# A change to a kernel

A Trainium2 kernel in raw Bass. Each change is traced through the code before it is run; then its result is given, and at the end why.

## The inputs

From the reference program:

~~~python
kernel_name = 'mk_rec_standalone_d1_rec_r8_d6fe87'
~~~

The reference program's inputs, by name, type and shape:

~~~text
r_dense_inputs: float32 [2048, 8]
r_sparse_inputs: int32 [2048, 3]
r_seq_inputs: int32 [2048, 40, 2]
r_item_inputs: int32 [2048, 2]
L0_rec_emb_sparse: float32 [3, 12500, 64]
L0_rec_emb_seq: float32 [2, 12500, 64]
L0_rec_att_W1: float32 [512, 80]
L0_rec_att_b1: float32 [80]
L0_rec_att_W2: float32 [80, 40]
L0_rec_att_b2: float32 [40]
L0_rec_att_Wf: float32 [40, 1]
L0_rec_att_bf: float32 [1]
L0_rec_bn_gamma: float32 [456]
L0_rec_bn_beta: float32 [456]
L0_rec_bn_mean: float32 [456]
L0_rec_bn_var: float32 [456]
L0_rec_ffn_W1: float32 [456, 80]
L0_rec_ffn_b1: float32 [80]
L0_rec_ffn_a1: float32 [80]
L0_rec_ffn_W2: float32 [80, 40]
L0_rec_ffn_b2: float32 [40]
L0_rec_ffn_a2: float32 [40]
L0_rec_out_W: float32 [40, 1]
L0_rec_out_b: float32 [1]
~~~

## The kernel

This version passes the check below. Parts that the changes do not touch are left out, as marked.

~~~python
from contextlib import ExitStack
import concourse.bass as bass
from concourse import mybir
F32 = mybir.dt.float32
I32 = mybir.dt.int32
BF16 = mybir.dt.bfloat16
ALU = mybir.AluOpType
ACT = mybir.ActivationFunctionType
AX = mybir.AxisListType
P = 128
MASKED = -2.0 ** 32 + 1
BN_EPS = 0.001
def build(nc, dense, sparse, seq, item, emb_sparse, emb_seq, att_w1, att_b1, att_w2, att_b2, att_wf, att_bf,
          bn_gamma, bn_beta, bn_mean, bn_var, ffn_w1, ffn_b1, ffn_a1, ffn_w2, ffn_b2, ffn_a2, out_w, out_b, identity, out):
    ROWS, L, NB = seq.shape
    V, E = emb_seq.shape[1:]
    NS, ND = sparse.shape[1], dense.shape[1]
    D = NB * E
    A1, A2 = att_w2.shape
    H1, H2 = ffn_w2.shape
    TILES = ROWS // P
    PAIRS = TILES // 2
    G = 4
    GROUPS = L // G
    N = G * P
    SEQ, NX = L * NB, L * NB + NB
    W = 2 * P
    EARLY = 7
    UP = 64
    MP = 3
    LAST = GROUPS - 1
    SD = L - MP
    MC = MP * P
    MK = MP * NB
    VH = V // 2
    CH = -(-VH // P)
    FULL = VH // CH
# ... lines 38 to 45 stand in the diff
    sparse_table = emb_sparse.rearrange("n v e -> (n v) e")
    USER, ITEM, DENSE = (0, D), (D, D), (2 * D, ND)
    SPARSE_A, SPARSE_B = (2 * D + ND, 2 * E), (2 * D + ND + 2 * E, (NS - 2) * E)
    CHUNKS = [USER, ITEM, DENSE, SPARSE_A, SPARSE_B]
    ctx = ExitStack()
    with ctx:
        def sb(name, shape, dt=F32):
            return ctx.enter_context(nc.sbuf_tensor(name, shape, dt))
        def ps(name):
            return ctx.enter_context(nc.psum_tensor(name, [P, 512], F32))
        def sem(name):
            return ctx.enter_context(nc.semaphore(name))
        raw = sb("raw", [P, TILES + 1, NX], I32)
        raw_sparse = sb("raw_sparse", [P, TILES, NS], I32)
        idx_sparse = sb("idx_sparse", [P, TILES, NS], I32)
        wrap = sb("wrap", [P, NX])
        table_start = sb("table_start", [P, NX])
        idx = [sb(f"idx{h}", [P, NX], I32) for h in range(2)]
# ... lines 64 to 74 stand in the diff
        lane = sb("lane", [P, 1], I32)
        lane_key = sb("lane_key", [P, 1])
# ... lines 77 to 108 left out
        hist_t = sb("hist_t", [P, 2, N])
        prod_t = sb("prod_t", [P, 2, N])
        hidden1 = sb("hidden1", [A1, 2, N])
        hidden2 = pool[:, spare:spare + N // 2]
# ... lines 113 to 118 stand in the diff
        item_part = sb("item_part", [A1, P])
        logit = sb("logit", [P, L])
# ... lines 121 to 129 left out
        early_sum, odd_sum, user = (pool[:, spare + N // 2 + i * D:spare + N // 2 + (i + 1) * D] for i in range(3))
        x = [sb(f"x{h}", [P, 3, P]) for h in range(2)]
        part = sb("part", [H1, P + ROWS])
        x_sparse = pool[:, 0:2 * W].rearrange("p (k w) -> p k w", k=2)
# ... lines 134 to 140 stand in the diff
        sums = ps("sums")
        grown = [ps(f"grown{n}") for n in range(NB)]
        pre2, logits = mid[:, 0:N // 2], mid[:, N // 2:N // 2 + L]
        even_acc, odd_acc = sums[:, 0:D], sums[:, D:2 * D]
        idx_loaded = sem("idx_loaded")
        idx_rest_loaded = sem("idx_rest_loaded")
# ... lines 147 to 188 left out
        sum_step = sem("sum_step")
        user_step = sem("user_step")
# ... lines 191 to 198 stand in the diff
        piece_ready = sem("piece_ready")
        key_step = sem("key_step")
        keys_ready = sem("keys_ready")
        keys_turned = sem("keys_turned")
        keys_copied = sem("keys_copied")
        keys_stored = sem("keys_stored")
        keys_landed = [sem(f"keys_landed{h}") for h in range(2)]
        lanes_ready = sem("lanes_ready")
        rel_ready = sem("rel_ready")
        rel_used = sem("rel_used")
        hot_ready = sem("hot_ready")
        hot_used = sem("hot_used")
        grown_done = sem("grown_done")
        picked_ready = sem("picked_ready")
        rows_turned = sem("rows_turned")
        rows_copied = sem("rows_copied")
# ... lines 215 to 229 left out
        def wait(eng, semaphore, count):
            eng.wait_ge(semaphore, count)
            eng.nop(nofuse=True)
        block = ctx.enter_context(nc.Block())
        @block.sync
        def _(sp):
            seq_t = seq.rearrange("(t p) l n -> p t (l n)", p=P)
            item_tiles = item.rearrange("(t p) n -> p t n", p=P)
            sparse_tiles = sparse.rearrange("(t p) n -> p t n", p=P)
            with nc.allow_non_contiguous_dma(reason="short index rows and vectors by partition"):
# ... lines 240 to 245 stand in the diff
                sp.dma_start(w2[:, 0:A2], att_w2).then_inc(att_weights_loaded, 16)
                for half in range(2):
                    rows = slice(UP * half, UP * half + A2)
                    sp.dma_start(b2[rows, :], att_b2.rearrange("(p o) -> p o", o=1)).then_inc(att_weights_loaded, 16)
# ... lines 250 to 258 stand in the diff
                    for v, vector in enumerate((bn_gamma, bn_beta, bn_mean, bn_var)):
                        sp.dma_start(bn[0:k, v, c:c + 1], vector[first:first + k].rearrange("(p o) -> p o", o=1))\
                            .then_inc(ffn_weights_loaded, 16)
                for tile, vector in ((fb1, ffn_b1), (fa1, ffn_a1), (fb2, ffn_b2), (fa2, ffn_a2), (ob, out_b)):
# ... lines 263 to 276 stand in the diff
                    load_keys(half, pair * 2 + (half + 2))
            sp.wait_ge(picked_ready, TILES - 1)
            load_keys(0, TILES)
            sp.wait_ge(score_ready, PAIRS)
            sp.dma_start(out.rearrange("r o -> o r"), score[:, :]).then_inc(stored, 16)
            sp.wait_ge(stored, 16)
# ... lines 283 to 285 left out
        def _(gp):
            def gather(rows, table, index, landed):
                gp.indirect_dma_start(rows, None, table, bass.IndirectOffsetOnAxis(ap=index, axis=0)).then_inc(landed, 16)
            gp.iota(lane[:, :], [[0, 1]], base=0, channel_multiplier=1).then_inc(lane_numbered, 1)
            with gp.Fori(0, PAIRS) as pair:
                for half in range(2):
# ... lines 292 to 297 stand in the diff
                    for g in range(GROUPS):
                        if g == LAST:
                            landed = last_landed[half]
                        elif g == LAST - 1:
                            landed = eighth_landed[half]
                        else:
                            landed = group_landed[g % 2]
# ... lines 305 to 317 left out
        def _(pe):
# ... lines 319 to 324 left out
            for kind in range(2):
                last = nc.tensor.transpose(grown[1][0:(TILES + 1) * MK, kind * P:(kind + 1) * P], key_half[:, kind, :],
                                           ident[:, :])
            last.then_inc(keys_turned, 1)
            pe.wait_ge(fold_ready, 1)
            pe.wait_ge(keys_copied, 1)
            def finish(done, half):
                pe.wait_ge(user_ready, done)
                nc.tensor.transpose(mid[:, 3 * P:4 * P], user[:, :], ident[:, :]).then_inc(user_turned, 1)
                pe.wait_ge(user_copied, done)
                pe.sem_inc(tile_consumed, 1)
                for c in (1, 2, 0):
# ... lines 337 to 343 stand in the diff
                    base = tile * GROUPS
                    def turn_group(g):
                        if g < LAST - 1:
                            pe.wait_ge(group_ready, tile * (LAST - 1) + (g + 1))
                        elif g == LAST - 1:
                            pe.wait_ge(eighth_landed[half], 16 * G * NB * (pair + 1))
                        else:
                            pe.wait_ge(last_landed[half], 16 * NB * (pair + 1))
                        for j in range(1 if g == LAST else G):
                            step = g * G + j
                            last = nc.tensor.transpose(turned[g % 2][:, j * P:(j + 1) * P],
                                                       hist[:, half, step * D:(step + 1) * D], ident[:, :])
                        if g == LAST:
                            pe.wait_ge(picked_ready, tile + 1)
                            for n in range(NB):
# ... lines 359 to 377 stand in the diff
                        pe.wait_ge(group_copied, base + (g + 1))
                        nc.tensor.matmul(pre1[g % 2][0:A1, :], w1_hist[:, :], hist_t[:, g % 2, :], start=True, stop=False)
                        pe.wait_ge(product_ready, base + (g + 1))
                        nc.tensor.matmul(pre1[g % 2][0:A1, :], w1_prod, prod_t[:, g % 2, :], start=False, stop=True)\
                            .then_inc(layer1_done, 1)
                    def layer2(g):
                        pe.wait_ge(hidden1_ready, base + (g + 1))
                        for k in range(2):
                            last = nc.tensor.matmul(pre2[UP * k:UP * (k + 1), :], w2[:, :],
                                                    hidden1[:, g % 2, k * N // 2:(k + 1) * N // 2], start=True, stop=True)
                        last.then_inc(layer2_done, 1)
                    def logits_of(g):
                        pe.wait_ge(hidden2_ready, base + (g + 1))
                        for j in range(2):
# ... lines 392 to 414 stand in the diff
                        if g >= 2:
                            logits_of(g - 2)
                        if g == 1:
# ... lines 418 to 442 stand in the diff
                pe.wait_ge(sparse_landed[p], 2 * 16 * NS)
                for h in range(2):
                    rows = sparse_rows[:, 2 * p + h, :]
                    nc.tensor.transpose(turned[0][:, h * P:(h + 1) * P], rows[:, 0:2 * E], ident[:, :])
                    last = nc.tensor.transpose(turned[0][0:SPARSE_B[1], W + h * P:W + (h + 1) * P], rows[:, 2 * E:NS * E],
                                               ident[:, :])
                last.then_inc(sparse_turned, 1)
# ... lines 450 to 457 left out
            def output(p):
# ... lines 459 to 461 left out
                nc.tensor.matmul(sums[0:1, 0:W], ow[:, :], y2[:, :], start=True, stop=True).then_inc(score_done, 1)
# ... lines 463 to 469 left out
            ffn2(PAIRS - 1)
            output(PAIRS - 1)
# ... lines 472 to 507 stand in the diff
            act.wait_ge(bn_ready, 1)
            def normalised(to, c, region):
# ... lines 510 to 526 stand in the diff
                    base = tile * GROUPS
                    def copy_group(g, slot):
                        act.wait_ge(group_turned, base + (g + 1))
                        nc.scalar.copy(hist_t[:, slot, :], turned[slot][:, :]).then_inc(group_copied, 1)
                    def sigmoid1(g, slot):
                        act.wait_ge(item_added, base + (g + 1))
                        nc.scalar.activation(hidden1[:, slot, :], pre1[slot][0:A1, :], ACT.Sigmoid).then_inc(hidden1_ready, 1)
# ... lines 534 to 550 left out
                    for g in range(2, EARLY - 1):
                        sigmoid2(g - 2)
                        copy_group(g + 1, 1 - g % 2)
                        sigmoid1(g, g % 2)
                    act.wait_ge(keys_landed[1 - half], 32 * (pair + (1 + half)))
# ... lines 556 to 579 stand in the diff
                    nc.scalar.activation(rescale[:, :], neg_max_early[:, :], ACT.Exp, bias=neg_max[:, :], scale=-1.0)
                    nc.scalar.activation(weight[:, EARLY * G:L], logit[:, EARLY * G:L], ACT.Exp, bias=neg_max[:, :],
                                         accum_out=total_late[:, :]).then_inc(weights_ready, 1)
                    act.preload_act_table(ACT.Sigmoid)
            finish(TILES + 1, 1).then_inc(part_ready, 1)
            def copy_sparse(p):
# ... lines 586 to 588 left out
                normalised(x_sparse[0:k, 1, :], 4, turned[0][0:k, W:2 * W]).then_inc(sparse_copied, 1)
# ... lines 590 to 592 left out
            def score_of(p):
                wait(act, score_done, p + 1)
# ... lines 595 to 601 left out
            add_bias2(PAIRS - 1)
            score_of(PAIRS - 1)
# ... lines 604 to 612 stand in the diff
            nc.vector.memset(bn[:, :, :], 1.0)
            nc.vector.memset(raw[:, TILES, :], 0)
            nc.vector.memset(dense_rows[:, TILES, :], 0.0)
            for h in range(2):
                nc.vector.memset(x[h][:, :, :], 0.0)
            dve.sem_inc(softmax_step, 2)
            nc.vector.memset(masked_logit[:, :], MASKED)
            nc.vector.memset(eps[:, :], BN_EPS)
            for n in range(NB):
                last = nc.vector.memset(table_start[:, n:NX:NB], float(n * V))
            last.then_inc(padded, 1)
            dve.wait_ge(padded, 1)
            def row_numbers(tile, half):
                before = tile * 3
                nc.vector.tensor_scalar(wrap[:, :], raw[:, tile, :], 0.0, float(V), ALU.is_lt, ALU.mult).then_inc(idx_step, 1)
                dve.wait_ge(idx_step, before + 1)
                nc.vector.tensor_tensor(wrap[:, :], wrap[:, :], raw[:, tile, :], ALU.add).then_inc(idx_step, 1)
                dve.wait_ge(idx_step, before + 2)
                nc.vector.tensor_scalar(wrap[:, :], wrap[:, :], 0.0, float(V - 1), ALU.max, ALU.min).then_inc(idx_step, 1)
                dve.wait_ge(idx_step, before + 3)
                nc.vector.tensor_tensor(idx[half][:, :], wrap[:, :], table_start[:, :], ALU.add).then_inc(idx_ready, 1)
                nc.vector.tensor_scalar(masked[half][:, :].rearrange("p (g j k) -> p g j k", j=2, k=2),
                                        raw[:, tile, 0:SEQ:NB].rearrange("p (g k j) -> p g j k", k=2, j=2),
# ... lines 636 to 641 stand in the diff
            dve.wait_ge(lane_numbered, 1)
            nc.vector.tensor_scalar(upper[:, :], lane[:, :], float(E), None, ALU.is_ge)
            nc.vector.tensor_scalar(lane_key[:, :], lane[:, :], -float(CH), None, ALU.mult).then_inc(lanes_ready, 1)
            dve.wait_ge(ident_ready, 16)
            nc.vector.tensor_tensor(fold[:, :], ident[:, 0:E], ident[:, E:2 * E], ALU.add).then_inc(fold_ready, 1)
            key_steps = [0]
            def key_done(instruction):
                key_steps[0] += 1
# ... lines 650 to 679 stand in the diff
                steps[0] += 1
                instruction.then_inc(bn_step, 1)
# ... lines 682 to 687 left out
            settled(nc.vector.tensor_tensor(t, t, v, ALU.mult))
            settled(nc.vector.tensor_scalar(t, t, -0.5, 1.5, ALU.mult, ALU.add))
            settled(nc.vector.tensor_tensor(r, r, t, ALU.mult))
# ... lines 691 to 697 stand in the diff
            nc.vector.tensor_tensor(wrap_sparse[:, :, :], wrap_sparse[:, :, :], raw_sparse[:, :, :], ALU.add)\
                .then_inc(sparse_idx_step, 1)
# ... lines 700 to 703 left out
            for n in range(NS):
# ... lines 705 to 721 stand in the diff
                    tile = pair * 2 + half
                    base = tile * GROUPS
                    def product(g, slot):
                        dve.wait_ge(group_copied, base + (g + 1))
                        nc.vector.tensor_tensor(prod_t[:, slot, :].rearrange("p (l b) -> p l b", b=P),
                                                turned[slot][:, :].rearrange("p (l b) -> p l b", b=P),
                                                item_t[:, :].unsqueeze(1).broadcast_to([P, G, P]), ALU.mult)\
                            .then_inc(product_ready, 1)
                    def add_item(g, slot):
                        dve.wait_ge(layer1_done, base + (g + 1))
                        columns = pre1[slot][0:A1, :].rearrange("p (l b) -> p l b", b=P)
                        nc.vector.tensor_tensor(columns, columns, item_part[:, :].unsqueeze(1).broadcast_to([A1, G, P]),
                                                ALU.add).then_inc(item_added, 1)
                    def pick():
                        dve.wait_ge(hot_used, tile * CH + (CH + HOTS))
                        for n in range(NB):
                            last = nc.vector.scalar_tensor_tensor(picked[:, n, :], keys[half][:, 1, n * MC:(n + 1) * MC],
                                                                  upper[:, :], grown[n][:, 0:MC], ALU.is_equal, ALU.mult)
                        last.then_inc(picked_ready, 1)
                    row_numbers(tile + 1, 1 - half)
                    nc.vector.tensor_copy(dense_now[:, 1 - half, :], dense_rows[:, tile + 1, :]).then_inc(dense_ready, 1)
# ... lines 743 to 762 stand in the diff
                        nc.vector.copy_predicated(logit[:, part], masked[half][:, part], masked_logit[:, part])\
# ... lines 764 to 766 left out
                    def add_group(g, begin=(None, None)):
                        for k in range(G):
                            row = hist[:, half, (g * G + k) * D:(g * G + k + 1) * D]
# ... lines 770 to 772 left out
                            if k < 2 and begin[k] == "empty":
                                nc.vector.tensor_scalar(acc, row, by, None, ALU.mult).then_inc(sum_step, 1)
# ... lines 775 to 777 left out
                            else:
                                dve.wait_ge(sum_step, before + (g * G + k - 1))
                                nc.vector.scalar_tensor_tensor(acc, row, by, acc, ALU.mult, ALU.add).then_inc(sum_step, 1)
                    early, late = slice(0, EARLY * G), slice(EARLY * G, L)
                    dve.wait_ge(early_logits_done, tile + 1)
# ... lines 783 to 809 stand in the diff
                    dve.wait_ge(merge_step, tile * 2 + 1)
                    nc.vector.tensor_tensor(neg_max[:, :], neg_max_early[:, :], neg_max_late[:, :], ALU.min).then_inc(max_ready, 1)
                    wait(dve, weights_ready, tile + 1)
                    nc.vector.tensor_scalar(early_sum[:, :], early_sum[:, :], rescale[:, :], None, ALU.mult)\
                        .then_inc(early_sum_step, 1)
                    nc.vector.scalar_tensor_tensor(total[:, :], total_early[:, :], rescale[:, :], total_late[:, :],
                                                   ALU.mult, ALU.add).then_inc(merge_step, 1)
# ... lines 817 to 864 left out
    rows = inputs["r_dense_inputs"].shape[0]
# ... lines 866 to 869 left out
~~~

## The check

Each version is built for the chip and then run in the instruction-level simulator with its race detector on. The run must end, and the outputs must be finite and agree with the reference within bounds. A version can fail by a data race, a semaphore race, a deadlock, NaN or inf, wrong values, a read of memory that it has not written, or a refusal by the build. The simulator fills memory that was never written with NaN and refuses most reads of bytes that still belong to an earlier tile.

## Change 1, to the kernel above

~~~diff
--- before.py
+++ after.py
@@ -38,8 +38,12 @@
     SHORT = VH - FULL * CH
     SPLITS = 3
     HOTS = 14
-    PER = 6
-    assert FULL == P - 1 and 0 < SHORT < CH and (2 * CH) % HOTS == 0 and (EARLY + 1) * PER < CH and V % 2 == 0 and MP == G - 1
+    PER = 5
+    AHEAD = 13
+    RANGES = [(0, 13), (13, 25), (25, 37), (37, 49)]
+    PIECES = len(RANGES) * NB
+    SLOTS = 3
+    assert FULL == P - 1 and 0 < SHORT < CH and (2 * CH) % HOTS == 0 and AHEAD + EARLY * PER + 1 == CH and RANGES[-1][1] == CH and V % 2 == 0 and MP == G - 1
     assert D == P and A2 <= UP and TILES % 2 == 0 and GROUPS % 2 == 0 and EARLY == 7 and GROUPS == 10
     key_rows = nc.dram_tensor("key_rows", (2, (TILES + 1) * MK, P), F32).ap()
     seq_table = emb_seq.rearrange("n v e -> (n v) e")
@@ -64,11 +68,12 @@
         masked = [sb(f"masked{h}", [P, L], I32) for h in range(2)]
         masked_logit = sb("masked_logit", [P, L])
         hist = sb("hist", [P, 2, L * D])
-        stage = sb("stage", [P, 2, CH * E])
         split = [sb(f"split{n}", [P, CH, SPLITS, 2 * E], BF16) for n in range(NB)]
-        hot = stage.rearrange("p s e -> p (s e)").bitcast(BF16)[:, 0:HOTS * NB * MC].rearrange("p (h c) -> p h c", h=HOTS)
-        pool = stage.rearrange("p s e -> p (s e)")
         spare = HOTS * NB * MC // 2
+        pool = sb("pool", [P, spare + N // 2 + 3 * D])
+        hot = pool[:, 0:spare].bitcast(BF16).rearrange("p (h c) -> p h c", h=HOTS)
+        PIECE = RANGES[0][1] * 2 * E
+        staged = [hist[:, 1, k * PIECE:(k + 1) * PIECE].rearrange("p (c e) -> p c e", e=2 * E) for k in range(SLOTS)]
         keys = [sb(f"keys{h}", [P, 2, NB * MC]) for h in range(2)]
         RB, RC = 3, NB * MC // 3
         rel = [sb(f"rel{h}", [P, RB, RC + 8], BF16) for h in range(2)]
@@ -113,6 +118,7 @@
         KEYS = (TILES + 1) * MK
         early_use = prod_t.rearrange("p s n -> p (s n)")
         key_raw = early_use[:, 0:KEYS].rearrange("p (t m) -> p t m", m=MK)
+        key_int = early_use[:, 3 * KEYS + 2 * P:6 * KEYS + 2 * P].bitcast(I32).rearrange("p (k t m) -> p k t m", k=3, m=MK)
         key_half = early_use[:, KEYS:3 * KEYS].rearrange("p (k m) -> p k m", k=2)
         key_t = early_use[0:KEYS, 3 * KEYS:3 * KEYS + 2 * P].rearrange("r (k b) -> r k b", k=2)
         item_t = sb("item_t", [P, P])
@@ -134,7 +140,7 @@
         z1, n1, y1 = (pool[0:H1, (2 + i) * W:(3 + i) * W] for i in range(3))
         z2, n2, y2 = (pool[0:H2, (5 + i) * W:(6 + i) * W] for i in range(3))
         score = pool[0:1, 8 * W:8 * W + ROWS]
-        assert 8 * W + ROWS <= spare and spare + N // 2 + 3 * D <= 2 * CH * E
+        assert 8 * W + ROWS <= spare
         turned = [ps(f"turned{s}") for s in range(2)]
         pre1 = [ps(f"pre1{s}") for s in range(2)]
         mid = ps("mid")
@@ -191,8 +197,9 @@
         user_ready = sem("user_ready")
         sparse_idx_step = sem("sparse_idx_step")
         sparse_idx_ready = sem("sparse_idx_ready")
-        stage_cleared = sem("stage_cleared")
-        table_staged = [sem(f"table_staged{s}") for s in range(2)]
+        table_cleared = sem("table_cleared")
+        piece_landed = [sem(f"piece_landed{k}") for k in range(SLOTS)]
+        seq_rest_loaded = sem("seq_rest_loaded")
         high_ready = sem("high_ready")
         rest_ready = sem("rest_ready")
         middle_ready = sem("middle_ready")
@@ -240,6 +247,7 @@
                 sp.dma_start(raw[:, 0, 0:SEQ], seq_t[:, 0, :]).then_inc(idx_loaded, 16)
                 sp.dma_start(raw[:, 0, SEQ:NX], item_tiles[:, 0, :]).then_inc(idx_loaded, 16)
                 sp.dma_start(ident[:, :], identity).then_inc(ident_ready, 16)
+                sp.dma_start(raw[:, 1:TILES, 0:SEQ], seq_t[:, 1:TILES, :]).then_inc(seq_rest_loaded, 16)
                 sp.dma_start(w1_raw[:, :, :], att_w1.rearrange("(c p) n -> p c n", p=P)).then_inc(att_weights_loaded, 16)
                 sp.dma_start(b1[:, :], att_b1.rearrange("(p o) -> p o", o=1)).then_inc(att_weights_loaded, 16)
                 sp.wait_ge(padded, 1)
@@ -250,9 +258,6 @@
                     sp.dma_start(wf[rows, half:half + 1], att_wf).then_inc(att_weights_loaded, 16)
                 sp.dma_start(bf[:, :], att_bf.rearrange("(p o) -> p o", o=1).broadcast_to([P, 1]))\
                     .then_inc(att_weights_loaded, 16)
-                sp.dma_start(raw[:, 1:TILES, 0:SEQ], seq_t[:, 1:TILES, :]).then_inc(idx_rest_loaded, 16)
-                sp.dma_start(raw[:, 1:TILES, SEQ:NX], item_tiles[:, 1:TILES, :]).then_inc(idx_rest_loaded, 16)
-                sp.dma_start(raw_sparse[:, :, :], sparse_tiles).then_inc(idx_rest_loaded, 16)
                 sp.dma_start(dense_rows[:, 0:TILES, :], dense.rearrange("(t p) n -> p t n", p=P)).then_inc(ffn_weights_loaded, 16)
                 for c, (first, k) in enumerate(CHUNKS):
                     sp.dma_start(fw1[0:k, c, :], ffn_w1[first:first + k, :]).then_inc(ffn_weights_loaded, 16)
@@ -263,14 +268,13 @@
                     sp.dma_start(tile[:, :], vector.rearrange("(p o) -> p o", o=1)).then_inc(ffn_weights_loaded, 16)
                 sp.dma_start(fw2[:, :], ffn_w2).then_inc(ffn_weights_loaded, 16)
                 sp.dma_start(ow[:, :], out_w).then_inc(ffn_weights_loaded, 16)
+                sp.dma_start(raw[:, 1:TILES, SEQ:NX], item_tiles[:, 1:TILES, :]).then_inc(idx_rest_loaded, 16)
+                sp.dma_start(raw_sparse[:, :, :], sparse_tiles).then_inc(idx_rest_loaded, 16)
             def load_keys(half, tile):
                 for kind in range(2):
                     rows = key_rows[kind, bass.ds(tile * MK, MK), :].rearrange("m b -> (m b)")
                     sp.dma_start(keys[half][:, kind, :], rows.unsqueeze(0).broadcast_to([P, MK * P]))\
                         .then_inc(keys_landed[half], 16)
-            sp.wait_ge(keys_stored, 16)
-            load_keys(0, 0)
-            load_keys(1, 1)
             with sp.Fori(0, PAIRS - 1) as pair:
                 for half in range(2):
                     sp.wait_ge(picked_ready, pair * 2 + (half + 1))
@@ -292,6 +296,8 @@
                     tile = pair * 2 + half
                     wait(gp, idx_ready, tile + 1)
                     wait(gp, tile_consumed, tile + 2)
+                    if half == 1:
+                        wait(gp, piece_ready, PIECES)
                     for n in range(NB):
                         gather(items[:, half, n * E:(n + 1) * E], seq_table, idx[half][:, SEQ + n:SEQ + n + 1],
                                items_landed[half])
@@ -337,7 +343,19 @@
                     k = CHUNKS[c][1]
                     last = nc.tensor.matmul(mid[0:H1, 0:P], fw1[0:k, c, :], x[half][0:k, c, :], start=(c == 1), stop=(c == 0))
                 last.then_inc(part_done, 1)
-            pe.wait_ge(piece_ready, 2 * NB)
+            def grow(tile, half, first, end):
+                for c in range(first, end):
+                    slot = (half * CH + c) % HOTS
+                    for r, (begin, _) in enumerate(RANGES):
+                        if c == begin:
+                            pe.wait_ge(piece_ready, NB * (r + 1))
+                    pe.wait_ge(hot_ready, tile * CH + (c + 1))
+                    for n in range(NB):
+                        for k in range(SPLITS):
+                            last = nc.tensor.matmul(grown[n][:, 0:MC], split[n][:, c, k, :], hot[:, slot, n * MC:(n + 1) * MC],
+                                                    start=(c == 0 and k == 0), stop=(c == CH - 1 and k == SPLITS - 1))
+                    last.then_inc(hot_used, 1)
+            grow(0, 0, 0, AHEAD)
             with pe.Fori(0, PAIRS) as pair:
                 for half in range(2):
                     tile = pair * 2 + half
@@ -359,19 +377,9 @@
                                 last = nc.tensor.matmul(turned[g % 2][n * E:(n + 1) * E, P:N], fold[:, :], picked[:, n, :],
                                                         start=True, stop=True)
                         last.then_inc(group_turned, 1)
-                    def grow(first, end):
-                        for c in range(first, end):
-                            slot = (half * CH + c) % HOTS
-                            pe.wait_ge(hot_ready, tile * CH + (c + 1))
-                            for n in range(NB):
-                                for k in range(SPLITS):
-                                    last = nc.tensor.matmul(grown[n][:, 0:MC], split[n][:, c, k, :],
-                                                            hot[:, slot, n * MC:(n + 1) * MC],
-                                                            start=(c == 0 and k == 0), stop=(c == CH - 1 and k == SPLITS - 1))
-                            last.then_inc(hot_used, 1)
                     def turn_rows():
                         for j in range(MP):
-                            last = nc.tensor.transpose(grown[0][:, j * P:(j + 1) * P], hist_t[:, LAST % 2, (j + 1) * P:(j + 2) * P],
+                            last = nc.tensor.transpose(turned[0][:, j * P:(j + 1) * P], hist_t[:, LAST % 2, (j + 1) * P:(j + 2) * P],
                                                        ident[:, :])
                         last.then_inc(rows_turned, 1)
                     def layer1(g):
@@ -392,23 +400,22 @@
                             last = nc.tensor.matmul(logits[:, g * G + 2 * j:g * G + 2 * j + 2],
                                                     hidden2[:, j * P:(j + 1) * P], wf[:, :], start=True, stop=True)
                         return last
-                    pe.wait_ge(rows_copied, tile + 1)
-                    grow(0, PER)
                     pe.wait_ge(items_landed[half], 16 * NB * (pair + 1))
                     pe.wait_ge(dense_ready, tile + 1)
                     pe.wait_ge(softmax_step, tile * 4 + 1)
                     nc.tensor.transpose(mid[:, 0:P], items[:, half, :], ident[:, :])
                     nc.tensor.transpose(mid[0:ND, P:2 * P], dense_now[:, half, :], ident[:, :]).then_inc(item_turned, 1)
+                    pe.wait_ge(rows_copied, tile + 1)
                     turn_group(0)
                     pe.wait_ge(item_copied, tile + 1)
                     nc.tensor.matmul(mid[0:A1, 0:P], w1_item[:, :], item_t[:, :], start=True, stop=True)\
                         .then_inc(item_part_done, 1)
                     for g in range(EARLY):
-                        if g + 1 < EARLY:
-                            turn_group(g + 1)
-                        grow(g * PER + 6, g * PER + 8)
+                        at = AHEAD + g * PER
+                        turn_group(g + 1)
+                        grow(tile, half, at, at + 2)
                         layer1(g)
-                        grow(g * PER + 8, g * PER + 10)
+                        grow(tile, half, at + 2, at + 4)
                         if g == 0:
                             pe.wait_ge(item_part_ready, tile + 1)
                             finish(tile + 1, 1 - half)
@@ -418,25 +425,31 @@
                             pe.wait_ge(part_ready, tile + 1)
                         if g >= 1:
                             layer2(g - 1)
-                        grow(g * PER + 10, g * PER + 12)
+                        grow(tile, half, at + 4, at + PER)
+                    grow(tile, half, CH - 1, CH)
                     logits_of(EARLY - 2)
                     layer2(EARLY - 1)
                     logits_of(EARLY - 1).then_inc(early_logits_done, 1)
-                    turn_group(EARLY)
-                    grow((EARLY + 1) * PER, CH)
                     layer1(EARLY)
+                    turn_group(EARLY + 1)
                     pe.wait_ge(softmax_step, tile * 4 + 3)
                     layer2(EARLY)
+                    pe.wait_ge(picked_ready, tile + 1)
+                    grow(tile + 1, 1 - half, 0, 2)
+                    layer1(EARLY + 1)
                     logits_of(EARLY)
-                    turn_group(EARLY + 1)
-                    layer1(EARLY + 1)
+                    grow(tile + 1, 1 - half, 2, 4)
                     turn_group(EARLY + 2)
+                    layer2(EARLY + 1)
+                    grow(tile + 1, 1 - half, 4, 6)
                     layer1(EARLY + 2)
+                    logits_of(EARLY + 1)
                     turn_rows()
-                    layer2(EARLY + 1)
-                    logits_of(EARLY + 1)
+                    grow(tile + 1, 1 - half, 6, 8)
                     layer2(EARLY + 2)
+                    grow(tile + 1, 1 - half, 8, 10)
                     logits_of(EARLY + 2).then_inc(logits_done, 1)
+                    grow(tile + 1, 1 - half, 10, AHEAD)
             finish(TILES + 1, 1)
             pe.wait_ge(part_ready, TILES + 1)
             def turn_sparse(p):
@@ -472,36 +485,59 @@
         @block.scalar
         def _(act):
             act.sem_inc(rows_copied, 1)
+            def relate(half):
+                return nc.scalar.activation(rel[half][:, :, 0:RC], keys[half][:, 0, :].rearrange("p (a b) -> p a b", a=RB),
+                                            ACT.Identity, bias=lane_key[:, :])
             def load_piece(q):
-                n, first, slot = q // 2, q % 2 * VH, q % 2
-                body = emb_seq[n, first:first + FULL * CH, :].rearrange("(p c) e -> p (c e)", c=CH)
-                tail = emb_seq[n, first + FULL * CH:first + VH, :].rearrange("c e -> (c e)").unsqueeze(0)
-                act.dma_start(stage[0:112, slot, :], body[0:112, :]).then_inc(table_staged[slot], 16)
-                act.dma_start(stage[112:FULL, slot, :], body[112:FULL, :]).then_inc(table_staged[slot], 16)
-                act.dma_start(stage[FULL:P, slot, 0:SHORT * E], tail).then_inc(table_staged[slot], 16)
-            def split_piece(q, k):
-                n, h, slot = q // 2, q % 2, q % 2
-                return nc.scalar.copy(split[n][:, :, k, h * E:(h + 1) * E], stage[:, slot, :].rearrange("p (c e) -> p c e", e=E))
-            act.wait_ge(idx_loaded, 32)
-            act.wait_ge(stage_cleared, 1)
-            load_piece(0)
-            load_piece(1)
-            act.wait_ge(keys_turned, 1)
-            nc.scalar.copy(key_t[:, :, :], grown[1][0:(TILES + 1) * MK, 0:2 * P].rearrange("r (k b) -> r k b", k=2))\
-                .then_inc(keys_copied, 1)
-            act.wait_ge(keys_copied, 1)
-            act.dma_start(key_rows.rearrange("k r b -> r k b"), key_t[:, :, :]).then_inc(keys_stored, 16)
-            for n in range(NB):
-                for h in range(2):
-                    act.wait_ge(table_staged[h], 48 * (n + 1))
-                    split_piece(2 * n + h, 0).then_inc(high_ready, 1)
-                for h in range(2):
-                    act.wait_ge(rest_ready, 2 * n + h + 1)
-                    split_piece(2 * n + h, 1).then_inc(middle_ready, 1)
-                for h in range(2):
-                    if n + 1 < NB:
-                        act.wait_ge(piece_ready, 2 * n + h + 1)
-                        load_piece(2 * (n + 1) + h)
+                n, (first, end), k = q % NB, RANGES[q // NB], q % SLOTS
+                body = emb_seq[n, 0:2 * FULL * CH, :].rearrange("(p c) e -> p (c e)", c=2 * CH)
+                act.dma_start(staged[k][0:112, 0:end - first, :], body[0:112, first * 2 * E:end * 2 * E]).then_inc(piece_landed[k], 16)
+                act.dma_start(staged[k][112:FULL, 0:end - first, :], body[112:FULL, first * 2 * E:end * 2 * E])\
+                    .then_inc(piece_landed[k], 16)
+                held = min(end, SHORT) - first
+                if held > 0:
+                    tail = emb_seq[n, 2 * (FULL * CH + first):2 * (FULL * CH + first + held), :].rearrange("c e -> (c e)").unsqueeze(0)
+                    act.dma_start(staged[k][FULL:P, 0:held, :], tail).then_inc(piece_landed[k], 16)
+            landed = [0] * SLOTS
+            def split_high(q):
+                n, (first, end), k = q % NB, RANGES[q // NB], q % SLOTS
+                landed[k] += 16 * (3 if first < SHORT else 2)
+                act.wait_ge(piece_landed[k], landed[k])
+                nc.scalar.copy(split[n][:, first:end, 0, :], staged[k][:, 0:end - first, :]).then_inc(high_ready, 1)
+            def split_middle(q):
+                n, (first, end), k = q % NB, RANGES[q // NB], q % SLOTS
+                act.wait_ge(rest_ready, q + 1)
+                nc.scalar.copy(split[n][:, first:end, 1, :], staged[k][:, 0:end - first, :]).then_inc(middle_ready, 1)
+                if q + SLOTS < PIECES:
+                    act.wait_ge(piece_ready, q + 1)
+                    load_piece(q + SLOTS)
+            def load_keys(half, tile):
+                for kind in range(2):
+                    rows = key_rows[kind, tile * MK:(tile + 1) * MK, :].rearrange("m b -> (m b)")
+                    act.dma_start(keys[half][:, kind, :], rows.unsqueeze(0).broadcast_to([P, MK * P]))\
+                        .then_inc(keys_landed[half], 16)
+            act.wait_ge(table_cleared, 1)
+            for q in range(SLOTS):
+                load_piece(q)
+            for q in range(PIECES):
+                split_high(q)
+                if q > 0:
+                    split_middle(q - 1)
+                if q == 3:
+                    act.wait_ge(keys_turned, 1)
+                    nc.scalar.copy(key_t[:, :, :], grown[1][0:(TILES + 1) * MK, 0:2 * P].rearrange("r (k b) -> r k b", k=2))\
+                        .then_inc(keys_copied, 1)
+                    act.wait_ge(keys_copied, 1)
+                    act.dma_start(key_rows.rearrange("k r b -> r k b"), key_t[:, :, :]).then_inc(keys_stored, 16)
+                if q == 4:
+                    act.wait_ge(keys_stored, 16)
+                    load_keys(0, 0)
+                    load_keys(1, 1)
+                if q == 5:
+                    act.wait_ge(lanes_ready, 1)
+                    act.wait_ge(keys_landed[0], 32)
+                    relate(0).then_inc(rel_ready, 1)
+            split_middle(PIECES - 1)
             act.wait_ge(ffn_weights_loaded, FFN_LOADS)
             act.wait_ge(padded, 1)
             nc.scalar.activation(std[:, :], bn[:, 3, :], ACT.Sqrt, bias=eps[:, :]).then_inc(std_ready, 1)
@@ -510,17 +546,11 @@
                 k = CHUNKS[c][1]
                 return nc.scalar.activation(to, region, ACT.Identity, scale=bn_scale[0:k, c:c + 1],
                                             bias=bn_shift[0:k, c:c + 1])
-            def relate(half):
-                return nc.scalar.activation(rel[half][:, :, 0:RC], keys[half][:, 0, :].rearrange("p (a b) -> p a b", a=RB),
-                                            ACT.Identity, bias=lane_key[:, :])
             def finish(done, half):
                 act.wait_ge(user_turned, done)
                 normalised(x[half][:, 0, :], 0, mid[:, 3 * P:4 * P]).then_inc(user_copied, 1)
                 wait(act, part_done, done)
                 return nc.scalar.activation(part[:, bass.ds((done - 1) * P, P)], mid[0:H1, 0:P], ACT.Identity, bias=fb1[:, :])
-            act.wait_ge(lanes_ready, 1)
-            act.wait_ge(keys_landed[0], 32)
-            relate(0).then_inc(rel_ready, 1)
             with act.Fori(0, PAIRS) as pair:
                 for half in range(2):
                     tile = pair * 2 + half
@@ -556,24 +586,24 @@
                     act.wait_ge(rel_used, tile + 1)
                     relate(1 - half).then_inc(rel_ready, 1)
                     sigmoid2(EARLY - 3)
+                    copy_group(EARLY, EARLY % 2)
                     sigmoid1(EARLY - 1, 0)
                     sigmoid2(EARLY - 2)
                     sigmoid2(EARLY - 1)
-                    copy_group(EARLY, EARLY % 2)
                     act.preload_act_table(ACT.Exp)
                     act.wait_ge(early_max_ready, tile + 1)
                     nc.scalar.activation(weight[:, 0:EARLY * G], logit[:, 0:EARLY * G], ACT.Exp, bias=neg_max_early[:, :],
                                          accum_out=total_early[:, :]).then_inc(early_weights_ready, 1)
                     act.preload_act_table(ACT.Sigmoid)
                     sigmoid1(EARLY, 1)
+                    copy_group(EARLY + 1, 0)
                     sigmoid2(EARLY)
-                    copy_group(EARLY + 1, 0)
                     sigmoid1(EARLY + 1, 0)
                     copy_group(EARLY + 2, 1)
                     sigmoid2(EARLY + 1)
                     sigmoid1(EARLY + 2, 1)
                     act.wait_ge(rows_turned, tile + 1)
-                    nc.scalar.copy(hist[:, half, SD * D:L * D], grown[0][:, 0:MC]).then_inc(rows_copied, 1)
+                    nc.scalar.copy(hist[:, half, SD * D:L * D], turned[0][:, 0:MC]).then_inc(rows_copied, 1)
                     sigmoid2(EARLY + 2)
                     act.preload_act_table(ACT.Exp)
                     act.wait_ge(max_ready, tile + 1)
@@ -604,9 +634,9 @@
         @block.vector
         def _(dve):
             dve.sem_inc(rel_used, 1)
-            for slot in range(2):
-                last = nc.vector.memset(stage[3 * P // 4:P, slot, SHORT * E:CH * E], 0.0)
-            last.then_inc(stage_cleared, 1)
+            for k in range(SLOTS):
+                last = nc.vector.memset(staged[k][3 * P // 4:P, :, :], 0.0)
+            last.then_inc(table_cleared, 1)
             nc.vector.memset(w2[:, :], 0.0)
             nc.vector.memset(b2[:, :], 0.0)
             nc.vector.memset(wf[:, :], 0.0)
@@ -636,6 +666,28 @@
                                         0.0, None, ALU.is_equal)
             dve.wait_ge(idx_loaded, 32)
             row_numbers(0, 0)
+            def rest(q):
+                n, (first, end), k = q % NB, RANGES[q // NB], q % SLOTS
+                dve.wait_ge(high_ready, q + 1)
+                whole = staged[k][:, 0:end - first, :]
+                nc.vector.tensor_tensor(whole, whole, split[n][:, first:end, 0, :], ALU.subtract).then_inc(rest_ready, 1)
+            def low(q):
+                n, (first, end), k = q % NB, RANGES[q // NB], q % SLOTS
+                dve.wait_ge(middle_ready, q + 1)
+                nc.vector.tensor_tensor(split[n][:, first:end, 2, :], staged[k][:, 0:end - first, :], split[n][:, first:end, 1, :],
+                                        ALU.subtract).then_inc(piece_ready, 1)
+            def heat(tile, half, first, end):
+                for c in range(first, end):
+                    slot = (half * CH + c) % HOTS
+                    dve.wait_ge(hot_used, tile * CH + (c + 1))
+                    last = nc.vector.tensor_scalar(hot[:, slot, :], rel[half][:, :, 0:RC], float(c), None, ALU.is_equal)
+                    last.then_inc(hot_ready, 1)
+                if end == CH:
+                    dve.wait_ge(hot_ready, tile * CH + CH)
+                    dve.sem_inc(rel_used, 1)
+            rest(0)
+            rest(1)
+            low(0)
             dve.wait_ge(att_weights_loaded, ATT_LOADS)
             nc.vector.tensor_tensor(w1_item[:, :], w1_raw[:, 0, :], w1_raw[:, 2, :], ALU.add)
             nc.vector.tensor_tensor(w1_hist[:, :], w1_raw[:, 1, :], w1_raw[:, 2, :], ALU.subtract).then_inc(w1_ready, 1)
@@ -650,30 +702,25 @@
                 instruction.then_inc(key_step, 1)
                 dve.wait_ge(key_step, key_steps[0])
             chosen = raw[:, :, SD * NB:L * NB]
-            upper_half, key = (key_half[:, k, :].rearrange("p (t n j) -> p t j n", n=NB, j=MP) for k in (1, 0))
-            as_read = key_raw[:, :, :].rearrange("p t (j n) -> p t j n", n=NB)
-            dve.wait_ge(idx_rest_loaded, 48)
+            by_table = [key_half[:, k, :].rearrange("p (t n j) -> p t j n", n=NB, j=MP) for k in range(2)]
+            row, pair_of, odd_of = (key_int[:, k, :, :] for k in range(3))
+            dve.wait_ge(seq_rest_loaded, 16)
             key_done(nc.vector.tensor_scalar(key_raw[:, :, :], chosen, 0.0, float(V), ALU.is_lt, ALU.mult))
             key_done(nc.vector.tensor_tensor(key_raw[:, :, :], key_raw[:, :, :], chosen, ALU.add))
-            key_done(nc.vector.tensor_scalar(key_raw[:, :, :], key_raw[:, :, :], 0.0, float(V - 1), ALU.max, ALU.min))
-            for t in range(TILES + 1):
-                last = nc.vector.tensor_scalar(upper_half[:, t, :, :], as_read[:, t, :, :], float(VH), None, ALU.is_ge)
-            key_done(last)
-            for t in range(TILES + 1):
-                last = nc.vector.scalar_tensor_tensor(key[:, t, :, :], upper_half[:, t, :, :], -float(VH), as_read[:, t, :, :],
-                                                      ALU.mult, ALU.add)
+            key_done(nc.vector.tensor_scalar(row, key_raw[:, :, :], 0.0, float(V - 1), ALU.max, ALU.min))
+            nc.vector.tensor_scalar(pair_of, row, 1, None, ALU.arith_shift_right)
+            key_done(nc.vector.tensor_scalar(odd_of, row, 1, None, ALU.bitwise_and))
+            for k, of in ((0, pair_of), (1, odd_of)):
+                for t in range(TILES + 1):
+                    last = nc.vector.tensor_copy(by_table[k][:, t, :, :], of[:, t, :].rearrange("p (j n) -> p j n", n=NB))
             last.then_inc(keys_ready, 1)
-            for n in range(NB):
-                for h in range(2):
-                    dve.wait_ge(high_ready, 2 * n + h + 1)
-                    whole = stage[:, h, :].rearrange("p (c e) -> p c e", e=E)
-                    nc.vector.tensor_tensor(whole, whole, split[n][:, :, 0, h * E:(h + 1) * E], ALU.subtract)\
-                        .then_inc(rest_ready, 1)
-                for h in range(2):
-                    dve.wait_ge(middle_ready, 2 * n + h + 1)
-                    whole = stage[:, h, :].rearrange("p (c e) -> p c e", e=E)
-                    nc.vector.tensor_tensor(split[n][:, :, 2, h * E:(h + 1) * E], whole, split[n][:, :, 1, h * E:(h + 1) * E],
-                                            ALU.subtract).then_inc(piece_ready, 1)
+            for q in range(2, PIECES):
+                rest(q)
+                low(q - 1)
+                if q == 6:
+                    dve.wait_ge(rel_ready, 1)
+                    heat(0, 0, 0, AHEAD)
+            low(PIECES - 1)
             v, r, t = (bn_x[:, i, :] for i in range(3))
             steps = [0]
             def settled(instruction):
@@ -691,7 +738,7 @@
             settled(nc.vector.tensor_tensor(bn_scale[:, :], bn[:, 0, :], r, ALU.mult))
             settled(nc.vector.tensor_tensor(t, bn[:, 2, :], bn_scale[:, :], ALU.mult))
             nc.vector.tensor_tensor(bn_shift[:, :], bn[:, 1, :], t, ALU.subtract).then_inc(bn_ready, 1)
-            dve.wait_ge(idx_rest_loaded, 48)
+            dve.wait_ge(idx_rest_loaded, 32)
             nc.vector.tensor_scalar(wrap_sparse[:, :, :], raw_sparse[:, :, :], 0.0, float(V), ALU.is_lt, ALU.mult)\
                 .then_inc(sparse_idx_step, 1)
             dve.wait_ge(sparse_idx_step, 1)
@@ -705,17 +752,6 @@
                 last = nc.vector.tensor_scalar(idx_sparse[:, :, n], wrap_sparse[:, :, n], float(n * V), None, ALU.add)
             last.then_inc(sparse_idx_ready, 1)
             nc.vector.tensor_copy(dense_now[:, 0, :], dense_rows[:, 0, :]).then_inc(dense_ready, 1)
-            def heat(tile, half, first, end):
-                for c in range(first, end):
-                    slot = (half * CH + c) % HOTS
-                    dve.wait_ge(hot_used, tile * CH + (c + 1))
-                    last = nc.vector.tensor_scalar(hot[:, slot, :], rel[half][:, :, 0:RC], float(c), None, ALU.is_equal)
-                    last.then_inc(hot_ready, 1)
-                if end == CH:
-                    dve.wait_ge(hot_ready, tile * CH + CH)
-                    dve.sem_inc(rel_used, 1)
-            dve.wait_ge(rel_ready, 1)
-            heat(0, 0, 0, 12)
             dve.sem_inc(user_ready, 1)
             with dve.Fori(0, PAIRS) as pair:
                 for half in range(2):
@@ -743,20 +779,22 @@
                     wait(dve, item_copied, tile + 1)
                     product(0, 0)
                     product(1, 1)
-                    heat(tile, half, 12, 18)
+                    heat(tile, half, AHEAD, AHEAD + 5)
                     wait(dve, item_part_ready, tile + 1)
                     add_item(0, 0)
                     product(2, 0)
-                    heat(tile, half, 18, 21)
+                    heat(tile, half, AHEAD + 5, AHEAD + 10)
                     add_item(1, 1)
-                    heat(tile, half, 21, 24)
+                    heat(tile, half, AHEAD + 10, AHEAD + 12)
                     for g in range(2, EARLY - 1):
+                        at = AHEAD + PER * g
                         product(g + 1, 1 - g % 2)
-                        heat(tile, half, PER * g + 12, PER * g + 15)
+                        heat(tile, half, at + 2, at + 5)
                         add_item(g, g % 2)
-                        heat(tile, half, PER * g + 15, PER * g + 18)
+                        heat(tile, half, at + 5, at + 7)
+                    product(EARLY, EARLY % 2)
+                    heat(tile, half, AHEAD + PER * (EARLY - 1) + 2, CH)
                     add_item(EARLY - 1, 0)
-                    heat(tile, half, PER * EARLY + 6, CH)
                     def masked_logits(part, step_before):
                         nc.vector.tensor_scalar(logit[:, part], logits[:, part], bf[:, :], None, ALU.add).then_inc(softmax_step, 1)
                         wait(dve, softmax_step, step_before + 1)
@@ -783,27 +821,31 @@
                     masked_logits(early, tile * 4 + 2)
                     nc.vector.tensor_reduce(neg_max_early[:, :], logit[:, early], AX.X, ALU.max, negate=True)\
                         .then_inc(early_max_ready, 1)
-                    product(EARLY, EARLY % 2)
+                    add_item(EARLY, EARLY % 2)
+                    pick()
+                    dve.wait_ge(rel_ready, tile + 2)
+                    heat(tile + 1, 1 - half, 0, 2)
                     wait(dve, early_weights_ready, tile + 1)
                     add_group(0, begin=("empty", "empty"))
+                    product(EARLY + 1, (EARLY + 1) % 2)
                     add_group(1)
-                    add_item(EARLY, EARLY % 2)
+                    heat(tile + 1, 1 - half, 2, 4)
+                    add_item(EARLY + 1, (EARLY + 1) % 2)
                     add_group(2)
-                    pick()
+                    heat(tile + 1, 1 - half, 4, 6)
+                    product(EARLY + 2, (EARLY + 2) % 2)
                     add_group(3)
-                    product(EARLY + 1, (EARLY + 1) % 2)
+                    heat(tile + 1, 1 - half, 6, 8)
+                    add_item(EARLY + 2, (EARLY + 2) % 2)
                     add_group(4)
+                    heat(tile + 1, 1 - half, 8, 10)
                     add_group(5)
-                    add_item(EARLY + 1, (EARLY + 1) % 2)
-                    product(EARLY + 2, (EARLY + 2) % 2)
                     add_group(6)
                     dve.wait_ge(sum_step, before + EARLY * G)
                     nc.vector.tensor_copy(odd_sum[:, :], odd_acc).then_inc(early_sum_step, 1)
                     dve.wait_ge(early_sum_step, tile * 3 + 1)
                     nc.vector.tensor_tensor(early_sum[:, :], even_acc, odd_sum[:, :], ALU.add).then_inc(early_sum_step, 1)
-                    add_item(EARLY + 2, (EARLY + 2) % 2)
-                    dve.wait_ge(rel_ready, tile + 2)
-                    heat(tile + 1, 1 - half, 0, 12)
+                    heat(tile + 1, 1 - half, 10, AHEAD)
                     dve.wait_ge(logits_done, tile + 1)
                     masked_logits(late, tile * 4 + 4)
                     nc.vector.tensor_reduce(neg_max_late[:, :], logit[:, late], AX.X, ALU.max, negate=True).then_inc(merge_step, 1)
~~~

### Trace

**1. Hunks in order.**
- Constants: PER 5, AHEAD 13, four RANGES, PIECES, SLOTS 3.
- Buffers: `stage` goes. `pool` becomes its own tensor holding `hot`. `staged` is three windows of `hist[:, 1]`.
- `key_int` is added in `prod_t`. The size assertion is shortened.
- Semaphores: `table_cleared`, `piece_landed[3]`, `seq_rest_loaded`.
- SP: sequence rows load earlier, and the first `load_keys` move to ACT.
- GpSimd: `wait(gp, piece_ready, PIECES)` at half 1.
- PE: `grow` runs ahead of the tile, `turn_rows` writes `turned[0]`, and the tail is reordered.
- ACT: pieces by range, `relate(0)` inside the loading, `copy_group(7)` and `copy_group(8)` moved.
- DVE: clears, `rest`/`low`, integer keys, `heat` moved, tail reordered.

**2. Sizes.** E=64, NB=2, D=128, N=512, MC=384 and L=40 follow from the asserts and rearranges. CH is 13+35+1=49. `spare` is 14·2·384/2=5376. `pool` has 5376+256+384=6016 columns, 24064 bytes, against 2·49·64·4=25088 for the old `stage`. PIECE is 1664, and three windows take 4992 of 5120 columns. Space shrinks.

**3. Piece pipeline.** Is a staging slot overwritten early? `load_piece(q + SLOTS)` follows `act.wait_ge(piece_ready, q + 1)`, after `low(q)` has read the slot. `landed[k]` adds 48 or 32 under `first < SHORT`, the same condition as `held > 0`. Each reload comes after the preceding full count. Unloaded places on partition 127 hold zeros from `table_cleared` or finite leftovers, multiplied by zero in `grow`.

**4. Start-up cycle?** ACT does high(0), high(1), middle(0) and then needs `piece_ready` 1. DVE does rest(0), rest(1), low(0), which supplies it. Middle(1) then needs low(1), after the key code, which needs SP loads, the iota and the identity but no later ACT work. At q=3 `keys_turned` needs only `keys_ready` on the printed lines. DVE waits for `rel_ready` 1 after low(5). ACT reaches `relate(0)` at q=5, before high(6), and middle(5) follows at q=6. `rest(6)` needs high(6), which ACT issues after `relate(0)`. The order closes without a cycle.

**5. Key layout.** Partition p now holds rows 98p to 98p+97, two to a column, so the pair is 49p+c. `row >> 1` and `row & 1` match `lane_key` and `upper`. `key_int` lies after `key_t`, with no overlap. SP lost its `keys_stored` wait. ACT waits on it, then `rel_ready`, DVE and `picked_ready` carry the order to SP.

**6. Staging inside `hist[:, 1]`.** Could tile 1's gathers hit it? The half-1 wait for `piece_ready` 8 stands before them, and all lows are then complete.

**7. hot ring.** DVE heats 13–17, 18–22, 23–24, then three plus two for each g from 2 to 5, then 45–48. PE takes 13+5g to 17+5g, then 48. At g=2, columns 23 and 24 follow `add_item(1, 1)`, needing only layer1(1). Columns 25 to 27 follow product(3), whose turn PE already issued. At g=6, columns 45 and 46 need product(7), and `turn_group(7)` precedes them. A slot's prior column is 14 earlier and already consumed. The initial `hot_used` credit is in left-out lines. The parity holds, since 98 is divisible by 14.

**8. grown and turned banks.** `grow(tile + 1, ...)` follows `picked_ready`, so `pick` has read `grown`. `turn_rows` reuses `turned[0]` after layer1(9), which needs product(9), later on DVE than product(8). The next `turn_group(0)` follows `pe.wait_ge(rows_copied, tile + 1)`. After the loop, `part_ready` comes from ACT after its copy. The Trainium skill requires ordering by bank and quadrant, and these waits supply it.

**9. Tail cycle?** PE: layer1(7), turn(8), layer2(7), pick wait, grow 0–1, layer1(8), logits(7), grow 2–3, turn(9), layer2(8). DVE: add(7), pick, heat 0–1, product(8), heat 2–3, add(8). ACT copies group 8 before sigmoid2(7). Each need is supplied earlier. The extra growth for tile TILES has its heat, and PE takes it before `sparse_turned` lets ACT overwrite the hot bytes.

**10. First writers in the separate `pool`.** Who writes each part before its first read?
- `hot`: `heat`, before `hot_ready`.
- `hidden2`: by its name and use, `sigmoid2`, before `hidden2_ready`.
- `early_sum`: built by the DVE after the first accumulation.
- `user`: columns 5376+256+256=5888 to 6015.

At tile 0, g=0, PE runs `finish(tile + 1, 1 - half)`, that is `finish(1, 1)`. It waits `user_ready` ≥ 1, which the bare `dve.sem_inc(user_ready, 1)` before the loop meets. It then executes `nc.tensor.transpose(mid[:, 3 * P:4 * P], user[:, :], ident[:, :])`. No real user sum exists yet.

**11. What covered that read earlier?** Columns 5888–6015 lay in slot 1 of `stage` (3136–6271). The table DMAs filled partitions 0–126 there, and the memset and tail covered 127. So finite leftovers went through this dummy finish. Now staging lands in `hist[:, 1]`. The replaced memset clears `staged[k]`, not `pool`. The printed set-up clears `w2`, `b2`, `wf`, `bn`, `raw`, `dense_rows`, `x`, `masked_logit` and `eps`, and no added line writes `user`. Some set-up lines are left out, but the surrounding statements are BN and sparse-index arithmetic.

**12. Does it reach anything?** The transpose reads NaN fill over 128 columns and puts NaN into `mid`. ACT's `normalised(x[half][:, 0, :], ...)` reads it for `x[1]`, and the matmul and ACT's next activation lead from there to the first P columns of `part`. These look like dummy columns that need not reach `out`, but the unwritten read itself happens on every schedule.

**13. Weighing.** The staging, ring, bank and ordering changes close. The certain fault is PE's first transpose of `user`, bytes that only the old aliasing initialised. It comes at tile 0, before any output. The forecast is a read of never-written memory, with NaN in the intermediates as its symptom.

Verdict before the run: it reads memory that it has not written, or goes out of bounds (chance of passing: 9 in 100).

### Result

The version produced NaN or inf.

~~~text
NonfiniteError: mid has 16384 nan elements, 100%
~~~

## Trying a fix

Steps 10 to 12 name it: 16384 is 128 by 128, the whole output of the first `user` transpose into `mid`, so 100% is NaN. Repair: clear `user` before `padded`; DVE waits on `padded` before its bare `user_ready` increment, so the existing wait orders PE.

~~~diff
--- before.py
+++ after.py
@@ -644,4 +644,5 @@
             nc.vector.memset(raw[:, TILES, :], 0)
             nc.vector.memset(dense_rows[:, TILES, :], 0.0)
+            nc.vector.memset(user[:, :], 0.0)
             for h in range(2):
                 nc.vector.memset(x[h][:, :, :], 0.0)
~~~

The memset precedes the instruction that raises `padded`, DVE waits for that count, and only later raises `user_ready`; PE therefore transposes finite zeros. `user` has columns of its own in `pool`, so nothing staged is overwritten, and no semaphore count or space total changes. The remaining risk is a fault later in the reordered tail, or another unwritten part of `pool` in left-out lines, that the early stop hid. The printed waits there close. Chance of passing: 85 in 100.

The patched version passed the check.

The run confirms that clearing `user` removes the NaN and that no second fault shows on this check; the patched version was not run on a chip. The patch cures the unwritten read: the dummy pass now transposes defined zeros. It adds no wait and takes back no part of the change; it adds one clear at start-up. A clear just before `dve.sem_inc(user_ready, 1)` would also serve, with a wait for its completion between the two.

## Why change 1 failed

The deciding rule is the check's: memory that was never written holds NaN, and a primed semaphore count orders a read without supplying its data. Before the change, `pool` was a view of `stage`, so the table loads and the clear of `stage` gave the dummy pass finite bytes.

On a chip (not run) the stale bytes would likely do no harm: `finish(1, 1)` fills only the first P columns of `part`, an extra block beside ROWS, and `x[1]` is rewritten by `finish(3, 1)`. The readers of `part` are left out.

The trace in hindsight. Steps 10 and 11 decided the case, and both hold. The verdict named the unwritten read, while the run reported its symptom, the NaN that step 13 expected. The result settles step 11's doubt about left-out set-up lines: none of them wrote `user` in time. Step 4 on `keys_turned`, step 7's initial `hot_used` credit, step 9's last overwrite of the hot bytes and step 10's writers of `hidden2` rested on left-out lines or names; the patched version, which adds only the memset, supports them in the simulator and shows no second fault.

To carry over. When a buffer that shared bytes with another gets storage of its own, list each sub-view and find a write that is ordered before its first read, also where that read belongs to a dummy or primed first pass.
